# A change to a kernel

A Trainium2 kernel in raw Bass. Each change is traced through the code before it is run; then its result is given, and at the end why.

## The inputs

From the reference program:

~~~python
kernel_name = 'mk_seq_postln_d2_jaxref_r8_2f73bf'
~~~

The reference program's inputs, by name, type and shape:

~~~text
L0_attn_x: float32 [4, 1024, 128]
L0_attn_w_qkv: float32 [128, 384]
L0_attn_b_qkv: float32 [384]
L0_attn_w_proj: float32 [128, 128]
L0_attn_b_proj: float32 [128]
L0_ffn_Wr: float32 [128, 8]
L0_ffn_br: float32 [8]
L0_ffn_W1: float32 [8, 128, 512]
L0_ffn_b1: float32 [8, 512]
L0_ffn_W2: float32 [8, 512, 128]
L0_ffn_b2: float32 [8, 128]
L1_attn_Wq: float32 [128, 128]
L1_attn_bq: float32 [128]
L1_attn_Wk: float32 [128, 128]
L1_attn_bk: float32 [128]
L1_attn_Wv: float32 [128, 128]
L1_attn_bv: float32 [128]
L1_attn_Wo: float32 [128, 128]
L1_attn_bo: float32 [128]
L1_ffn_router_w: float32 [32, 128]
L1_ffn_router_bias: float32 [32]
L1_ffn_gate_w: float32 [32, 128, 128]
L1_ffn_up_w: float32 [32, 128, 128]
L1_ffn_down_w: float32 [32, 128, 128]
L1_ffn_sgate_w: float32 [512, 128]
L1_ffn_sup_w: float32 [512, 128]
L1_ffn_sdown_w: float32 [128, 512]
~~~

## The kernel

This version passes the check below. Parts that the changes do not touch are left out, as marked.

~~~python
import numpy as np
from contextlib import ExitStack
import concourse.bass as bass
from concourse import mybir
fp32 = mybir.dt.float32
bf16 = mybir.dt.bfloat16
i32 = mybir.dt.int32
u32 = mybir.dt.uint32
ALU = mybir.AluOpType
ACT = mybir.ActivationFunctionType
AX = mybir.AxisListType
P = 128
BATCH, SEQ, C = 4, 1024, 128
N = BATCH * SEQ
TILES = N // P
TB = SEQ // P
HALF = 512
HEADS, HD = 16, 8
EPS = 1e-5
STEPS_A, STEPS_QKV, STEPS_PROJECTION = 4, 5, 2
E0, H0, K0 = 8, 512, 2
CAP = int(np.ceil(1.2 * N / E0))
SLOTS0 = -(-CAP // P) * P
ROWS0 = E0 * SLOTS0
E1, H1, K1 = 32, 128, 4
TILES1 = N * K1 // P + E1
ROWS1 = TILES1 * P
CLEARS1 = 4
HS = H1 * K1
WIDE = C + 1
OUT_OF_RANGE = 1.0e6
GH = 4
STEPS = BATCH * HEADS // GH
# ... lines 34 to 40 left out
class Order:
    def __init__(self, engine, sem, base=0):
        self.engine, self.sem, self.base, self.count = engine, sem, base, 0
    def done(self, instruction):
        self.count += 1
        instruction.then_inc(self.sem, 1)
        self.engine.wait_ge(self.sem, self.base + self.count)
def repeat(engine, times):
    def run(body):
        body(0)
# ... lines 51 to 56 stand in the diff
class Mem:
    def __init__(self, nc, ctx):
        self.nc, self.ctx = nc, ctx
    def sb(self, name, shape, dt=fp32):
        return self.ctx.enter_context(self.nc.sbuf_tensor(name, shape, dt))
    def sem(self, name):
        return self.ctx.enter_context(self.nc.semaphore(name))
def tiles(i, n=TB):
    return bass.ds(i * n, n)
def stage_setup(nc, G, I):
    with ExitStack() as ctx:
        M = Mem(nc, ctx)
        filled, shaped = M.sem("filled"), M.sem("shaped")
        with nc.Block() as block:
            @block.gpsimd
            def _(pool):
                pool.memset(G.ident[:], 0.0).then_inc(filled, 1)
                pool.memset(G.ones[:], 1.0).then_inc(filled, 1)
                pool.memset(G.before[:], 1.0).then_inc(filled, 1)
                pool.memset(G.minus_half[:], -0.5).then_inc(filled, 1)
                pool.memset(G.blank[:, 0:C], 0.0).then_inc(filled, 1)
                pool.memset(G.blank[:, C:WIDE], OUT_OF_RANGE).then_inc(filled, 1)
# ... lines 79 to 87 left out
                pool.affine_select(out=G.before[:], in_=G.before[:], compare_op=ALU.is_gt, fill=0.0,
                                   base=0, pattern=[[1, P]], channel_multiplier=-1).then_inc(shaped, 1)
                pool.wait_ge(shaped, 2)
def emit_clear(engine, dst, value, cleared):
    rows, width = dst.shape
    each = rows // P
# ... lines 94 to 99 stand in the diff
    dve.memset(var_eps[:, 0:1], 0.0)
    for t in range(TB - 1):
# ... lines 102 to 107 stand in the diff
        last = dve.tensor_scalar(out_tile(t), y(t), mv[:, t, 0:1], rstd[:, t:t + 1],
                                 ALU.subtract, ALU.mult)
    return last
# ... lines 111 to 122 stand in the diff
                in_=G.x_wide[:, t, :], in_offset=None, bounds_check=last_row,
                oob_is_err=False).then_inc(scattered, 16)
    pool.wait_ge(scattered, choices * TILES * 16)
def stage_linear_attention(nc, G, I):
    NORMED = 0
# ... lines 128 to 130 left out
    with ExitStack() as ctx:
        M = Mem(nc, ctx)
# ... lines 133 to 136 left out
        xT = M.sb("xT_in", [P, SEQ])
# ... lines 138 to 143 left out
        y, x_new = M.sb("y_rows", [P, TB, C]), M.sb("x_new", [P, TB, C])
        xT_new = M.sb("xT_new", [P, SEQ])
        stats, mv = M.sb("stats", [P, TB, 6]), M.sb("mv", [P, TB, 2])
        var_eps, rstd = M.sb("var_eps", [P, TB]), M.sb("rstd", [P, TB])
# ... lines 148 to 153 left out
        att_done, attT_psum, attT_done = M.sem("att_done"), M.sem("attT_psum"), M.sem("attT_done")
        y_done, y_taken = M.sem("y_done"), M.sem("y_taken")
        xb_done = M.sem("xb_done")
        norm_done, xT_psum, xT_copied = M.sem("norm_done"), M.sem("xT_psum"), M.sem("xT_copied")
        logits_psum, logits_done, x_kept = M.sem("logits_psum"), M.sem("logits_done"), M.sem("x_kept")
        front_steps, ones_set = M.sem("front_steps"), M.sem("ones_set")
        B = G.bank
# ... lines 161 to 308 left out
                def _(i):
                    wait_past(pool, y_taken, i * 2)
                    pool.tensor_tensor(x_bias[:], G.x_rows[:, tiles(i), :],
                                       bproj[:, None, :].to_broadcast([P, TB, C]), ALU.add).then_inc(xb_done, 1)
                    emit_norm_pool(pool, G, NORMED + i, var_eps, rstd)
# ... lines 314 to 388 left out
        self.E, self.K, self.G = experts, chosen, G
# ... lines 390 to 402 left out
        self.row = M.sb(name + "_row", [P, TILES])
# ... lines 404 to 422 left out
        last = dve.tensor_tensor(R.onehot[:, k], R.G.iota_e[:, None, 0:R.E].to_broadcast([P, TILES, R.E]),
                                 R.across(R.top_at_f[:, :, k]), ALU.is_equal)
# ... lines 425 to 444 left out
        last = dve.tensor_copy(R.by_expert[:, :, c * per:c * per + w],
                               total_bank[c][:, 0:w * R.E].rearrange("p (t e) -> p e t", e=R.E))
# ... lines 447 to 452 left out
        last = dve.tensor_tensor(R.position[:, c * per:c * per + w, :],
                                 before_bank[c][:, 0:w * R.E].rearrange("p (t e) -> p t e", e=R.E),
                                 R.by_expert[:, :, c * per:c * per + w].rearrange("p e t -> p t e"), ALU.add)
# ... lines 456 to 462 left out
        M = Mem(nc, ctx)
        R = Router(M, G, E0, K0, "r0")
        gate = M.sb("gate_of", [P, TILES, E0])
# ... lines 466 to 469 left out
        count, tried, spread = M.sb("count", [P, 3]), M.sb("tried", [P, 3]), M.sb("spread", [P, E0])
# ... lines 471 to 474 left out
        loaded, gateT_psum, cnt_in, cnt_out = M.sem("loaded"), M.sem("gateT_psum"), M.sem("cnt_in"), M.sem("cnt_out")
        gate_done, found_done, limit_psum, vec_loop = M.sem("gate_done"), M.sem("found_done"), M.sem("limit_psum"), M.sem("vec_loop")
        above_done, above_psum = M.sem("above_done"), M.sem("above_psum")
        B = G.bank
# ... lines 479 to 481 left out
            def _(sp):
                sp.dma_start(same_expert[:], I["c_same_expert"]).then_inc(loaded, 16)
                sp.dma_start(first_of[:], I["c_first_of"]).then_inc(loaded, 16)
                sp.dma_start(R.goes_on[:].rearrange("p e t -> p (e t)"),
                             I["c_goes_on"][:, 0:E0 * TILES].to_broadcast([P, E0 * TILES])).then_inc(loaded, 16)
            @block.scalar
            def _(act):
                emit_exp(act, R)
# ... lines 490 to 558 left out
def stage_experts0(nc, G, I):
# ... lines 560 to 563 left out
    with ExitStack() as ctx:
        M = Mem(nc, ctx)
        two = range(2)
        w1 = [M.sb(f"w1_{u}", [P, H0]) for u in two]
        w2 = [M.sb(f"w2_{u}", [P, HC, C]) for u in two]
        b1 = [M.sb(f"b1_{u}", [P, HC]) for u in two]
# ... lines 570 to 576 stand in the diff
        scattered, w_here = M.sem("scattered"), [M.sem(f"w_here{u}") for u in two]
        rows_here, y_kept = [M.sem(f"rows_here{u}") for u in two], [M.sem(f"y_kept{u}") for u in two]
        xT_psum, xT_done, h_psum, h_done = M.sem("xT_psum"), M.sem("xT_done"), M.sem("h_psum"), M.sem("h_done")
        y_psum, y_done = M.sem("y_psum"), M.sem("y_done")
        B = G.bank
        with nc.Block() as block:
# ... lines 583 to 589 stand in the diff
                        pool.indirect_dma_start(
                            out=G.expert_out0, out_offset=bass.IndirectOffsetOnAxis(ap=place[e % 2][:, t:t + 1], axis=0),
                            in_=y[e % 2][:, t, :], in_offset=None, bounds_check=K0 * N - 1,
# ... lines 593 to 596 left out
            def _(sp):
                @repeat(sp, E0 // 2)
                def _(i):
                    for u in two:
                        e = i * 2 + u
                        wait_past(sp, y_psum, i * 2 + u - 1)
# ... lines 603 to 606 left out
                        sp.dma_start(b2[u][:], I["b2"][bass.ds(e, 1), :].to_broadcast([P, C])).then_inc(w_here[u], 16)
                        sp.wait_ge(scattered, TILES * K0 * 16)
# ... lines 609 to 640 left out
            def _(act):
                @repeat(act, E0 // 2)
                def _(i):
                    for u in two:
# ... lines 645 to 650 left out
                        for c in range(HC):
                            act.wait_ge(h_psum, i * 2 * HC + u * HC + c + 1)
                            for n, (a, b) in enumerate(PARTS):
                                last = act.activation(hT[:, c, a:b], B[2 + 2 * (c % 2) + n][:, 0:b - a], ACT.Silu,
                                                      bias=b1[u][:, c:c + 1])
                            last.then_inc(h_done, 1)
            @block.vector
            def _(dve):
                @repeat(dve, E0 // 2)
                def _(i):
                    for u in two:
                        dve.wait_ge(y_psum, i * 2 + u + 1)
                        wait_past(dve, y_kept[u], i * (ST * 16))
                        dve.wait_ge(rows_here[u], i * 16 + 16)
                        dve.tensor_copy(place[u][:], rows[u][:, :, C]).then_inc(place_done, 1)
                        for n, (a, b) in enumerate(PARTS):
                            k = (b - a) // P
                            last = dve.tensor_tensor(y[u][:, a // P:b // P, :], B[6 + n][:, 0:b - a].rearrange("p (s c) -> p s c", c=C),
                                                     b2[u][:, None, :].to_broadcast([P, k, C]), ALU.add)
                        last.then_inc(y_done, 1)
def emit_combine_load(sp, b, got, here, expert_out, choices):
# ... lines 672 to 684 stand in the diff
    order_a.done(engine_a.tensor_copy(parts[1], rest))
    return engine_a.tensor_tensor(parts[2], rest, parts[1], ALU.subtract)
def stage_qkv(nc, G, I):
    GROUPS = HEADS // GH
    NORMED = 1 * BATCH
    with ExitStack() as ctx:
        M = Mem(nc, ctx)
        w_q, w_k, w_v = M.sb("wq_sb", [P, C]), M.sb("wk_sb", [P, C]), M.sb("wv_sb", [P, C])
        b_q, b_k, b_v = M.sb("bq1_sb", [P, 1]), M.sb("bk1_sb", [P, 1]), M.sb("bv1_sb", [P, C])
        x_new, xT = M.sb("qx_new", [P, TB, C]), M.sb("qxT", [P, SEQ])
        got, y = M.sb("got", [P, K0, TB, C]), M.sb("combined", [P, TB, C])
        got_here = M.sem("got_here")
# ... lines 697 to 703 stand in the diff
        norm_done, xT_psum, xT_done, x_kept = M.sem("norm_done"), M.sem("xT_psum"), M.sem("xT_done"), M.sem("x_kept")
        proj, qk_full = [M.sem("q_psum"), M.sem("k_psum")], [M.sem("q_full_done"), M.sem("k_full_done")]
        v_psum, v_done, v_kept = M.sem("v_psum"), M.sem("v_done"), M.sem("v_kept")
        part_done, rest_done, parts_kept = [M.sem("q_part"), M.sem("k_part")], [M.sem("q_rest_s"), M.sem("k_rest_s")], M.sem("parts_kept")
        B = G.bank
        with nc.Block() as block:
            @block.sync
            def _(sp):
                for dst, name in ((w_q, "Wq"), (w_k, "Wk"), (w_v, "Wv"), (b_q, "bq"), (b_k, "bk")):
# ... lines 713 to 735 stand in the diff
            @block.gpsimd
            def _(pool):
# ... lines 738 to 743 stand in the diff
                pe.wait_ge(weights, 6 * 16)
                @repeat(pe, BATCH)
                def _(i):
                    pe.wait_ge(norm_done, i + 1)
                    for t in range(TB):
                        mm = pe.transpose(B[t // 4][:, (t % 4) * P:(t % 4 + 1) * P], x_new[:, t, :], G.ident[:])
                        if t % 4 == 3:
                            mm.then_inc(xT_psum, 1)
                    for s, w in enumerate((w_q, w_k)):
                        for c in range(2):
                            if s == 0:
                                pe.wait_ge(xT_done, i * 2 + c + 1)
# ... lines 756 to 765 left out
            def _(act):
                @repeat(act, BATCH)
                def _(i):
                    wait_past(act, v_psum, i * 2)
                    for c in range(2):
                        act.wait_ge(xT_psum, i * 2 + c + 1)
                        act.activation(xT[:, c * HALF:(c + 1) * HALF], B[c][:], ACT.Copy).then_inc(xT_done, 1)
                    for s in range(2):
                        act.wait_ge(qk_full[s], i * 2 + 2)
                        wait_past(act, parts_kept, i * 96)
# ... lines 776 to 799 stand in the diff
                        if t % 4 == 0:
                            dve.wait_ge(v_psum, i * 2 + t // 4 + 1)
# ... lines 802 to 814 stand in the diff
        for seg in range(qt // 4 + 1):
            width = min(HALF, (qt + 1) * P - seg * HALF)
            heads = max(1, min(GH, HALF // width))
# ... lines 818 to 825 left out
BUFS = 3
# ... lines 827 to 854 left out
    count = lambda n: sum(map(len, schedule(*flags(n))))
# ... lines 856 to 873 left out
def stage_attention(nc, G, I):
    W4 = GH * SEQ
    with ExitStack() as ctx:
        M = Mem(nc, ctx)
# ... lines 878 to 892 left out
        order_sem, rows_done, neg_done = M.sem("order"), M.sem("rows_done"), M.sem("neg_done")
        PS, B = G.psum, G.bank
# ... lines 895 to 897 left out
        def emit_load(sp, s):
# ... lines 899 to 902 left out
            for j in range(3):
                sp.dma_start(qa[s.buf][j * HD * 3:(j + 1) * HD * 3].rearrange("r h n -> r (h n)"),
                             q.rearrange("o i (d h) n -> (o d) i (h n)", d=HD)).then_inc(here[s.buf], 16)
# ... lines 906 to 919 left out
                             max_parts[:, r, :]).then_inc(max_here[s.buf], 16)
# ... lines 921 to 928 stand in the diff
                pool.memset(maxima[:], -3.0e38).then_inc(preset, 1)
# ... lines 930 to 932 left out
                pool.affine_select(out=mask_q[:], in_=mask_q[:], compare_op=ALU.is_ge, fill=MASKED,
# ... lines 934 to 939 stand in the diff
                    sp.dma_start(qa[b][ALIBI_AT:ALIBI_AT + 3].rearrange("r h n -> r (h n)"),
# ... lines 941 to 944 left out
                def body(s, base, odd, flags):
                    first, more, more2 = flags
                    if more2:
                        if not first:
                            sp.wait_ge(pv, s.n * Q)
                            sp.wait_ge(ones_here, BUFS * 16)
                        emit_load(sp, s.next(2))
                    if more:
                        emit_max_rows(sp, s.next())
                run_steps(sp, body)
            @block.tensor
            def _(pe):
# ... lines 957 to 959 left out
                def emit_small(number, odd, s, what):
                    kind, ahead, u = what
# ... lines 962 to 1116 left out
                def body(s, base, odd, flags):
                    order = Order(dve, order_sem, before + 5 + (s.n - 1) * PER if not flags[0] else before)
                    n = 0
                    for slot in schedule(*flags):
                        for what in slot:
                            emit_small(base + n, (odd + n) % 2, s, what, order)
                            n += 1
                    assert order.count == (5 if flags[0] else PER if flags[1] else 2), order.count
# ... lines 1125 to 1128 left out
def stage_projection(nc, G, I):
    GROUPS = HEADS // GH
    NORMED = 2 * BATCH
    with ExitStack() as ctx:
        M = Mem(nc, ctx)
# ... lines 1134 to 1136 left out
        x_bias, y, x_new, xT = M.sb("p_bias", [P, TB, C]), M.sb("p_y", [P, TB, C]), M.sb("p_new", [P, TB, C]), M.sb("p_xT", [P, SEQ])
        stats, mv = M.sb("p_stats", [P, TB, 6]), M.sb("p_mv", [P, TB, 2])
        var_eps, rstd = M.sb("p_var_eps", [P, TB]), M.sb("p_rstd", [P, TB])
        weights = M.sem("weights")
        att_fixed, attT_psum, attT_done = M.sem("att_fixed"), M.sem("attT_psum"), M.sem("attT_done")
        y_psum, y_taken, xb_done = M.sem("y_psum"), M.sem("y_taken"), M.sem("xb_done")
        norm_done, x_kept, xT_psum, xT_done = M.sem("norm_done"), M.sem("x_kept"), M.sem("xT_psum"), M.sem("xT_done")
        logits_psum, logits_done, xT_kept = M.sem("logits_psum"), M.sem("logits_done"), M.sem("xT_kept")
        B = G.bank
        with nc.Block() as block:
            @block.sync
            def _(sp):
                sp.dma_start(w_o[:], I["Wo"]).then_inc(weights, 16)
                sp.dma_start(b_o[:], I["bo"].to_broadcast([P, C])).then_inc(weights, 16)
                sp.dma_start(w_r[:], I["Wr1"]).then_inc(weights, 16)
                sp.dma_start(b_r[:], I["br1"].to_broadcast([P, E1])).then_inc(weights, 16)
                @repeat(sp, BATCH)
                def _(i):
                    sp.wait_ge(norm_done, i + 1)
                    sp.dma_start(G.x_rows[:, tiles(i), :], x_new[:]).then_inc(x_kept, 16)
                    sp.wait_ge(xT_done, i * 2 + 2)
                    sp.dma_start(G.xT[:, bass.ds(i * SEQ, SEQ)], xT[:]).then_inc(xT_kept, 16)
                sp.wait_ge(x_kept, BATCH * 16)
                sp.wait_ge(xT_kept, BATCH * 16)
            @block.gpsimd
            def _(pool):
                pool.wait_ge(weights, 4 * 16)
                @repeat(pool, BATCH)
                def _(i):
                    wait_past(pool, y_taken, i * 2)
                    pool.tensor_tensor(x_bias[:], G.x_rows[:, tiles(i), :],
                                       b_o[:, None, :].to_broadcast([P, TB, C]), ALU.add).then_inc(xb_done, 1)
                    emit_norm_pool(pool, G, NORMED + i, var_eps, rstd)
# ... lines 1170 to 1180 stand in the diff
                    wait_past(pe, y_taken, i * 2)
                    for t in range(TB):
                        if t % 4 == 0:
                            pe.wait_ge(attT_done, i * 2 + t // 4 + 1)
                        mm = pe.matmul(B[2 + t // 4][:, (t % 4) * C:(t % 4 + 1) * C], attT[:, t * P:(t + 1) * P],
# ... lines 1186 to 1237 stand in the diff
    with ExitStack() as ctx:
        M = Mem(nc, ctx)
        R = Router(M, G, E1, K1, "r1")
        w_g, w_u, w_d = M.sb("sg_sb", [P, HS]), M.sb("su_sb", [P, HS]), M.sb("sd_sb", [P, HC, C])
        silu, hT = [M.sb(f"s_silu{u}", [P, HALF]) for u in range(2)], M.sb("s_hT", [P, HC, HALF])
# ... lines 1243 to 1249 stand in the diff
        before_bank, total_bank = [B[0], B[1]], [B[2], B[3]]
        with nc.Block() as block:
            @block.sync
            def _(sp):
                sp.dma_start(R.goes_on[:].rearrange("p e t -> p (e t)"),
                             I["c_goes_on"].to_broadcast([P, E1 * TILES])).then_inc(loaded, 16)
                sp.dma_start(w_g[:], I["sg"]).then_inc(loaded, 16)
                sp.dma_start(w_u[:], I["su"]).then_inc(loaded, 16)
                sp.dma_start(w_d[:], I["sd"]).then_inc(loaded, 16)
                sp.dma_start(G.w_gu[:], I["gu"]).then_inc(experts_loaded, 16)
                sp.dma_start(G.w_down[:], I["down"]).then_inc(experts_loaded, 16)
                sp.wait_ge(experts_loaded, 32)
            @block.gpsimd
# ... lines 1263 to 1269 stand in the diff
                pe.wait_ge(expert_done, 1)
                for c in range(2):
                    mm = pe.matmul(B[0][0:1, c * P:(c + 1) * P], expert_f[:, c:c + 1], G.ident[:],
                                   start=(c == 0), stop=True, skip_group_check=True)
                mm.then_inc(expert_psum, 1)
                pe.wait_ge(loaded, 4 * 16)
# ... lines 1276 to 1294 left out
            def _(act):
                emit_exp(act, R)
                @repeat(act, HALVES)
                def _(i):
                    for c in range(HC):
                        act.wait_ge(gu_psum, i * HC + c + 1)
                        if c < 2:
                            wait_past(act, h_done, i * HC)
                        else:
                            wait_past(act, h_done, i * HC + c - 1)
                        act.activation(silu[c % 2][:], B[4 + 2 * (c % 2)], ACT.Silu).then_inc(silu_done, 1)
# ... lines 1306 to 1335 left out
                def _(i):
                    for c in range(HC):
                        dve.wait_ge(silu_done, i * HC + c + 1)
                        wait_past(dve, y_psum, i)
                        dve.tensor_tensor(hT[:, c, :], B[5 + 2 * (c % 2)], silu[c % 2][:], ALU.mult).then_inc(h_done, 1)
                    dve.wait_ge(y_psum, i + 1)
                    dve.tensor_tensor(G.acc[:, bass.ds(i * 4, 4), :], B[1].rearrange("p (t n) -> p t n", t=4),
                                      G.x_rows[:, bass.ds(i * 4, 4), :], ALU.add).then_inc(acc_done, 1)
def stage_experts1(nc, G, I):
    FT, RING = 4, 4
    GROUPS = TILES1 // FT
    with ExitStack() as ctx:
        M = Mem(nc, ctx)
# ... lines 1349 to 1351 left out
        place, place_done = M.sb("g_place", [P, TILES1], u32), M.sem("place_done")
        xT = [M.sb(f"g_xT{u}", [P, FT * P]) for u in two]
# ... lines 1354 to 1356 left out
        xT_psum, xT_done, gu_psum, silu_done, h_done = M.sem("xT_psum"), M.sem("xT_done"), M.sem("gu_psum"), M.sem("silu_done"), M.sem("h_done")
        hT_psum, hT_done, y_psum, y_done = M.sem("hT_psum"), M.sem("hT_done"), M.sem("y_psum"), M.sem("y_done")
        B = G.bank
# ... lines 1360 to 1373 left out
            def _(sp):
                def load(n, v):
                    if not isinstance(n, int) or n >= RING:
                        sp.wait_ge(xT_psum, n - RING + 1)
                        sp.wait_ge(place_done, n - RING + 1)
                    sp.dma_start(rows[v][:], G.sorted1[bass.ds(n * (FT * P), FT * P), :]
                                 .rearrange("(s p) c -> p s c", p=P)).then_inc(here[v], 16)
                rolled(sp, load, RING, 0)
# ... lines 1382 to 1457 left out
                def body(n, v):
                    u = v % 2
                    if not isinstance(n, int) or n + 1 < GROUPS:
                        copy_xT(n + 1, 1 - u)
                    act.wait_ge(gu_psum, n + 1)
                    if not isinstance(n, int) or n >= 2:
                        act.wait_ge(h_done, n - 1)
                    act.activation(silu[u][:], GU(u)[:, :, 0, :], ACT.Silu).then_inc(silu_done, 1)
# ... lines 1466 to 1500 left out
            def _(pool):
                for n in range(GROUPS):
                    pool.wait_ge(y_done, n + 1)
                    for t in range(FT):
                        pool.indirect_dma_start(
                            out=G.expert_out1, out_offset=bass.IndirectOffsetOnAxis(ap=place[:, n * FT + t:n * FT + t + 1], axis=0),
                            in_=y[n % RING][:, t, :], in_offset=None, bounds_check=K1 * N - 1,
                            oob_is_err=False).then_inc(kept[n % RING], 16)
                for v in range(RING):
                    pool.wait_ge(kept[v], GROUPS // RING * FT * 16)
def stage_combine1(nc, G, I, out):
    NORMED = 3 * BATCH
    with ExitStack() as ctx:
        M = Mem(nc, ctx)
        two = range(2)
        got = [M.sb(f"f_got{u}", [P, K1, TB, C]) for u in two]
        y, x_new = M.sb("f_y", [P, TB, C]), [M.sb(f"f_new{u}", [P, TB, C]) for u in two]
        stats, mv = M.sb("f_stats", [P, TB, 6]), M.sb("f_mv", [P, TB, 2])
        var_eps, rstd = M.sb("f_var_eps", [P, TB]), M.sb("f_rstd", [P, TB])
        got_here = [M.sem(f"f_got_here{u}") for u in two]
        norm_done, stored = M.sem("norm_done"), [M.sem(f"stored{u}") for u in two]
        with nc.Block() as block:
# ... lines 1523 to 1535 stand in the diff
                                            lambda t: x_new[b % 2][:, t, :])
                    last.then_inc(norm_done, 1)
            @block.sync
            def _(sp):
                for b in two:
                    emit_combine_load(sp, b, got[b], got_here[b], G.expert_out1, K1)
                for b in range(BATCH):
                    sp.wait_ge(norm_done, b + 1)
                    sp.dma_start(out[b].rearrange("(t p) c -> p t c", p=P), x_new[b % 2][:]).then_inc(stored[b % 2], 16)
                    if b + 2 < BATCH:
                        emit_combine_load(sp, b + 2, got[b % 2], got_here[b % 2], G.expert_out1, K1)
                for u in two:
                    sp.wait_ge(stored[u], BATCH // 2 * 16)
class Shared:
    pass
def build(nc, I, out, upto=99):
    G = Shared()
    with ExitStack() as ctx:
        M = Mem(nc, ctx)
        G.psum = ctx.enter_context(nc.psum_tensor("psum", [P, 8, HALF], fp32))
        G.bank = [G.psum[:, b, :] for b in range(8)]
        G.x_wide = M.sb("x_rows", [P, TILES, WIDE])
        G.x_rows = G.x_wide[:, :, 0:C]
        G.blank = M.sb("blank", [P, WIDE])
# ... lines 1560 to 1566 stand in the diff
        G.k_steps = nc.dram_tensor("k_steps", [STEPS, 3, GH * HD, SEQ], bf16, kind="Internal").ap()
        G.v_steps = nc.dram_tensor("v_steps", [STEPS, P, TB * GH * (HD + 1)], fp32, kind="Internal").ap()
        G.sorted0 = nc.dram_tensor("sorted0", [ROWS0, WIDE], fp32, kind="Internal").ap()
        G.sorted1 = nc.dram_tensor("sorted1", [ROWS1, WIDE], fp32, kind="Internal").ap()
        G.expert_out1 = nc.dram_tensor("expert_out1", [K1 * N, C], fp32, kind="Internal").ap()
        G.expert_out0 = nc.dram_tensor("expert_out0", [K0 * N, C], fp32, kind="Internal").ap()
        G.iota_e, G.iota_p = M.sb("iota_e", [P, E1]), M.sb("iota_p", [P, 2])
        G.logits0 = M.sb("logits0", [P, TILES, E0])
# ... lines 1575 to 1578 left out
        G.gate0 = M.sb("gate0", [P, TILES, K0])
        G.to_row0 = M.sb("to_row0", [P, TILES, K0], u32)
# ... lines 1581 to 1584 left out
        G.att_steps = M.sb("att_steps", [P, STEPS * 2, 4, GH * HD])
# ... lines 1586 to 1589 left out
        G.xT = M.sb("xT_all", [P, N])
        G.logits1 = M.sb("logits1", [P, TILES, E1])
        stage_projection(nc, G, I)
        G.gate1, G.to_row1 = M.sb("gate1", [P, TILES, K1]), M.sb("to_row1", [P, TILES, K1], u32)
        G.tile_expert = M.sb("tile_expert", [1, 2 * P], i32)
        G.acc = M.sb("acc", [P, TILES, C])
        G.w_gu, G.w_down = M.sb("w_gu", [P, E1 * 2 * H1]), M.sb("w_down", [P, E1 * C])
# ... lines 1597 to 1603 left out
    parts = []
    for _ in range(3):
# ... lines 1606 to 1641 left out
    I = {k[3:]: nc.dram_tensor(k, a.shape, mybir.dt.from_np(a.dtype), kind="ExternalInput").ap()
         for k, a in arrays.items()}
# ... lines 1644 to 1647 left out
~~~

## The check

Each version is built for the chip and then run in the instruction-level simulator with its race detector on. The run must end, and the outputs must be finite and agree with the reference within bounds. A version can fail by a data race, a semaphore race, a deadlock, NaN or inf, wrong values, a read of memory that it has not written, or a refusal by the build. The simulator fills memory that was never written with NaN and refuses most reads of bytes that still belong to an earlier tile.

## Change 1, to the kernel above

~~~diff
--- before.py
+++ after.py
@@ -51,6 +51,12 @@
         with engine.Fori(1, times) as i:
             body(i)
     return run
+def one_ahead(engine, ahead, rest):
+    ahead(0)
+    rest(0, True)
+    with engine.Fori(1, BATCH - 1) as i:
+        rest(i, True)
+    rest(BATCH - 1, False)
 def wait_past(engine, sem, count):
     if not isinstance(count, int) or count > 0:
         engine.wait_ge(sem, count)
@@ -94,6 +100,9 @@
     return engine.dma_start(dst.rearrange("(p s) c -> p s c", s=each),
                             value[:, None, :].to_broadcast([P, each, width])).then_inc(cleared, 16)
 def emit_norm_vector(dve, G, order, i, y, stats, mv, var_eps, rstd, out_tile):
+    emit_norm_moments(dve, G, order, y, stats, mv, var_eps)
+    return emit_norm_scale(dve, G, i, y, mv, rstd, out_tile)
+def emit_norm_moments(dve, G, order, y, stats, mv, var_eps):
     for t in range(TB - 1):
         dve.bn_stats(stats[:, t, :], y(t))
     order.done(dve.bn_stats(stats[:, TB - 1, :], y(TB - 1)))
@@ -102,6 +111,7 @@
         dve.bn_aggr(mv[:, t, :], stats[:, t, :])
     order.done(dve.bn_aggr(mv[:, TB - 1, :], stats[:, TB - 1, :]))
     dve.tensor_scalar(var_eps[:], mv[:, :, 1], EPS, None, ALU.add).then_inc(G.var_ready, 1)
+def emit_norm_scale(dve, G, i, y, mv, rstd, out_tile):
     dve.wait_ge(G.rstd_ready, i + 1)
     last = None
     for t in range(TB):
@@ -111,12 +121,12 @@
 def emit_norm_pool(pool, G, i, var_eps, rstd):
     pool.wait_ge(G.var_ready, i + 1)
     pool.tensor_tensor(rstd[:], var_eps[:], G.minus_half[:, 0:TB], ALU.pow).then_inc(G.rstd_ready, 1)
-def emit_scatter(pool, G, to_row, choices, sorted_rows, last_row, placed, scattered):
+def emit_scatter(pool, G, to_row, choices, sorted_rows, last_row, scattered, before):
     for k in range(choices):
         if k:
             pool.wait_ge(scattered, k * TILES * 16)
-        pool.tensor_copy(G.x_wide[:, :, C], G.place_of[:, k, :]).then_inc(placed, 1)
-        pool.wait_ge(placed, k + 1)
+        pool.tensor_copy(G.x_wide[:, :, C], G.place_of[:, k, :]).then_inc(G.placed, 1)
+        pool.wait_ge(G.placed, before + k + 1)
         for t in range(TILES):
             pool.indirect_dma_start(
                 out=sorted_rows, out_offset=bass.IndirectOffsetOnAxis(ap=to_row[:, t, k:k + 1], axis=0),
@@ -570,7 +580,7 @@
         b2 = [M.sb(f"b2_{u}", [P, C]) for u in two]
         rows = [M.sb(f"rows_{u}", [P, ST, WIDE]) for u in two]
         place = [M.sb(f"place_{u}", [P, ST], u32) for u in two]
-        placed, place_done = M.sem("placed"), M.sem("place_done")
+        place_done = M.sem("place_done")
         xT = [M.sb(f"exT_{u}", [P, SLOTS0]) for u in two]
         hT = M.sb("hT", [P, HC, SLOTS0])
         y = [M.sb(f"ey_{u}", [P, ST, C]) for u in two]
@@ -583,7 +593,7 @@
             @block.gpsimd
             def _(pool):
                 pool.wait_ge(G.cleared, 2 * 16)
-                emit_scatter(pool, G, G.to_row0, K0, G.sorted0, ROWS0 - 1, placed, scattered)
+                emit_scatter(pool, G, G.to_row0, K0, G.sorted0, ROWS0 - 1, scattered, 0)
                 for e in range(E0):
                     pool.wait_ge(y_done, e + 1)
                     for t in range(ST):
@@ -672,13 +682,18 @@
     for k in range(choices):
         sp.dma_start(got[:, k], expert_out[bass.ds(b * SEQ + k * N, SEQ), :]
                      .rearrange("(t p) c -> p t c", p=P)).then_inc(here, 16)
-def emit_combine(dve, order, b, got, gate, choices, x, y):
-    for k in range(choices):
-        last = dve.tensor_tensor(got[:, k], got[:, k], gate[:, tiles(b), k:k + 1].to_broadcast([P, TB, C]), ALU.mult)
+def emit_product(engine, b, got, gate, k):
+    return engine.tensor_tensor(got[:, k], got[:, k], gate[:, tiles(b), k:k + 1].to_broadcast([P, TB, C]), ALU.mult)
+def emit_combine(dve, order, b, got, gate, choices, x, y, others):
+    for k in range(choices - choices // 2):
+        last = emit_product(dve, b, got, gate, k)
     order.done(last)
+    order.done(dve.tensor_tensor(y, got[:, 0], x, ALU.add))
     for k in range(1, choices):
-        order.done(dve.tensor_tensor(got[:, 0], got[:, 0], got[:, k], ALU.add))
-    order.done(dve.tensor_tensor(y, got[:, 0], x, ALU.add))
+        if k == choices - choices // 2:
+            others()
+        last = dve.tensor_tensor(y, y, got[:, k], ALU.add)
+        order.done(last)
 def emit_split(engine_a, order_a, x, parts, rest):
     order_a.done(engine_a.tensor_copy(parts[0], x))
     order_a.done(engine_a.tensor_tensor(rest, x, parts[0], ALU.subtract))
@@ -697,7 +712,7 @@
         stats, mv = M.sb("qstats", [P, TB, 6]), M.sb("qmv", [P, TB, 2])
         var_eps, rstd = M.sb("qvar_eps", [P, TB]), M.sb("qrstd", [P, TB])
         qk = [M.sb("q_full", [P, SEQ]), M.sb("k_full", [P, SEQ])]
-        rest = [M.sb("q_rest", [P, SEQ]), M.sb("k_rest", [P, SEQ])]
+        rest_of = [M.sb("q_rest", [P, SEQ]), M.sb("k_rest", [P, SEQ])]
         parts = [M.sb("q_parts", [P, 3, SEQ], bf16), M.sb("k_parts", [P, 3, SEQ], bf16)]
         v_rows = M.sb("v_rows", [P, GROUPS, TB, GH, HD + 1])
         weights, ones_set = M.sem("weights"), M.sem("ones_set")
@@ -713,23 +728,24 @@
                     sp.dma_start(dst[:], I[name]).then_inc(weights, 16)
                 sp.dma_start(b_v[:], I["bv"].to_broadcast([P, C])).then_inc(weights, 16)
                 emit_combine_load(sp, 0, got, got_here, G.expert_out0, K0)
-                def body(i, more):
+                def ahead(i):
                     sp.wait_ge(norm_done, i + 1)
+                    sp.dma_start(G.x_rows[:, tiles(i), :], x_new[:]).then_inc(x_kept, 16)
+                def rest(i, more):
                     if more:
+                        sp.wait_ge(G.var_ready, NORMED + i + 1)
                         emit_combine_load(sp, i + 1, got, got_here, G.expert_out0, K0)
-                    sp.dma_start(G.x_rows[:, tiles(i), :], x_new[:]).then_inc(x_kept, 16)
                     sp.wait_ge(v_done, i * TB + TB)
                     sp.dma_start(G.v_steps[bass.ds(i * GROUPS, GROUPS)].rearrange("g p n -> p g n"),
                                  v_rows[:].rearrange("p g t h e -> p g (t h e)")).then_inc(v_kept, 16)
-                    for s, store in enumerate((G.q_steps, G.k_steps)):
-                        for j in range(3):
+                    for j in range(3):
+                        for s, store in enumerate((G.q_steps, G.k_steps)):
                             sp.wait_ge(part_done[s], i * 3 + j + 1)
                             sp.dma_start(store[bass.ds(i * GROUPS, GROUPS), j], parts[s][:, j, :])\
                               .then_inc(parts_kept, 16)
-                body(0, True)
-                with sp.Fori(1, BATCH - 1) as i:
-                    body(i, True)
-                body(BATCH - 1, False)
+                        if j == 1 and more:
+                            ahead(i + 1)
+                one_ahead(sp, ahead, rest)
                 sp.wait_ge(x_kept, BATCH * 16)
                 sp.wait_ge(v_kept, BATCH * 16)
                 sp.wait_ge(parts_kept, BATCH * 6 * 16)
@@ -738,6 +754,8 @@
                 pool.memset(v_rows[:], 1.0).then_inc(ones_set, 1)
                 @repeat(pool, BATCH)
                 def _(i):
+                    pool.wait_ge(got_here, i * (K0 * 16) + K0 * 16)
+                    emit_product(pool, i, got, G.gate0, 1).then_inc(G.product_done, 1)
                     emit_norm_pool(pool, G, NORMED + i, var_eps, rstd)
             @block.tensor
             def _(pe):
@@ -776,24 +794,33 @@
                         act.activation(parts[s][:, 0, :], qk[s][:], ACT.Copy).then_inc(part_done[s], 1)
                     for s in range(2):
                         act.wait_ge(rest_done[s], i + 1)
-                        act.activation(parts[s][:, 1, :], rest[s][:], ACT.Copy).then_inc(part_done[s], 1)
+                        act.activation(parts[s][:, 1, :], rest_of[s][:], ACT.Copy).then_inc(part_done[s], 1)
             @block.vector
             def _(dve):
                 dve.wait_ge(weights, 6 * 16)
                 dve.wait_ge(ones_set, 1)
-                @repeat(dve, BATCH)
-                def _(i):
+                row = lambda t: y[:, t, :]
+                def moments(i):
                     order = Order(dve, G.steps, BATCH * STEPS_A + i * STEPS_QKV)
                     dve.wait_ge(got_here, i * (K0 * 16) + K0 * 16)
-                    emit_combine(dve, order, i, got, G.gate0, K0, G.x_rows[:, tiles(i), :], y[:])
+                    emit_combine(dve, order, i, got, G.gate0, K0, G.x_rows[:, tiles(i), :], y[:],
+                                 lambda: dve.wait_ge(G.product_done, i + 1))
+                    emit_norm_moments(dve, G, order, row, stats, mv, var_eps)
+                    assert order.count == STEPS_QKV
+                def scale(i):
                     wait_past(dve, x_kept, i * 16)
-                    last = emit_norm_vector(dve, G, order, NORMED + i, lambda t: y[:, t, :], stats, mv, var_eps, rstd,
-                                            lambda t: x_new[:, t, :])
-                    last.then_inc(norm_done, 1)
-                    for s, (bias, scale) in enumerate(((b_q, float(1 / np.sqrt(np.float32(HD)))), (b_k, 1.0))):
+                    wait_past(dve, xT_psum, i * 2)
+                    emit_norm_scale(dve, G, NORMED + i, row, mv, rstd, lambda t: x_new[:, t, :]).then_inc(norm_done, 1)
+                def ahead(i):
+                    moments(i)
+                    scale(i)
+                def rest(i, more):
+                    if more:
+                        moments(i + 1)
+                    for s, (bias, factor) in enumerate(((b_q, float(1 / np.sqrt(np.float32(HD)))), (b_k, 1.0))):
                         for c in range(2):
                             dve.wait_ge(proj[s], i * 2 + c + 1)
-                            dve.tensor_scalar(qk[s][:, c * HALF:(c + 1) * HALF], B[2 + 2 * s + c][:], bias[:], scale,
+                            dve.tensor_scalar(qk[s][:, c * HALF:(c + 1) * HALF], B[2 + 2 * s + c][:], bias[:], factor,
                                               ALU.add, ALU.mult).then_inc(qk_full[s], 1)
                     wait_past(dve, v_kept, i * 16)
                     for t in range(TB):
@@ -802,13 +829,15 @@
                         dve.tensor_tensor(v_rows[:, :, t, :, 0:HD],
                                           B[6 + t // 4][:, (t % 4) * P:(t % 4 + 1) * P].rearrange("p (g h e) -> p g h e", g=GROUPS, h=GH),
                                           b_v[:].rearrange("p (g h e) -> p g h e", g=GROUPS, h=GH), ALU.add).then_inc(v_done, 1)
+                    if more:
+                        scale(i + 1)
                     for s in range(2):
                         dve.wait_ge(part_done[s], i * 3 + 1)
-                        dve.tensor_tensor(rest[s][:], qk[s][:], parts[s][:, 0, :], ALU.subtract).then_inc(rest_done[s], 1)
+                        dve.tensor_tensor(rest_of[s][:], qk[s][:], parts[s][:, 0, :], ALU.subtract).then_inc(rest_done[s], 1)
                     for s in range(2):
                         dve.wait_ge(part_done[s], i * 3 + 2)
-                        dve.tensor_tensor(parts[s][:, 2, :], rest[s][:], parts[s][:, 1, :], ALU.subtract).then_inc(part_done[s], 1)
-                    assert order.count == STEPS_QKV
+                        dve.tensor_tensor(parts[s][:, 2, :], rest_of[s][:], parts[s][:, 1, :], ALU.subtract).then_inc(part_done[s], 1)
+                one_ahead(dve, ahead, rest)
 def max_units():
     units = []
     for qt in range(TB):
@@ -921,8 +950,6 @@
         with nc.Block() as block:
             @block.gpsimd
             def _(pool):
-                for q in range(CLEARS1):
-                    emit_clear(pool, G.sorted1[q * (ROWS1 // CLEARS1):(q + 1) * (ROWS1 // CLEARS1)], G.blank[:], G.cleared)
                 pool.memset(ident_b[:], 0.0).then_inc(preset, 1)
                 pool.memset(mask_q[:], 0.0).then_inc(preset, 1)
                 pool.memset(mask_k[:], 0.0).then_inc(preset, 1)
@@ -934,6 +961,8 @@
                                    base=0, pattern=[[-1, P]], channel_multiplier=1).then_inc(masks, 1)
                 pool.affine_select(out=mask_k[:], in_=mask_k[:], compare_op=ALU.is_ge, fill=MASKED,
                                    base=0, pattern=[[1, P]], channel_multiplier=-1).then_inc(masks, 1)
+                for q in range(CLEARS1):
+                    emit_clear(pool, G.sorted1[q * (ROWS1 // CLEARS1):(q + 1) * (ROWS1 // CLEARS1)], G.blank[:], G.cleared)
             @block.sync
             def _(sp):
                 for b in range(BUFS):
@@ -1170,11 +1199,11 @@
             @block.tensor
             def _(pe):
                 pe.wait_ge(weights, 4 * 16)
-                @repeat(pe, BATCH)
-                def _(i):
+                def ahead(i):
                     pe.wait_ge(att_fixed, i + 1)
-                    wait_past(pe, xT_done, i * 2)
                     for t in range(TB):
+                        if t % 4 == 0:
+                            wait_past(pe, attT_done, i * 2)
                         mm = pe.transpose(B[t // 4][:, (t % 4) * P:(t % 4 + 1) * P], att[:, t].rearrange("p g e -> p (g e)"), G.ident[:])
                         if t % 4 == 3:
                             mm.then_inc(attT_psum, 1)
@@ -1186,52 +1215,74 @@
                                        w_o[:], start=(t % 4 == 0), stop=True, skip_group_check=True)
                         if t % 4 == 3:
                             mm.then_inc(y_psum, 1)
+                def rest(i, more):
+                    if more:
+                        ahead(i + 1)
                     pe.wait_ge(norm_done, i + 1)
+                    wait_past(pe, xT_done, i * 2)
                     for t in range(TB):
-                        mm = pe.transpose(B[t // 4][:, (t % 4) * P:(t % 4 + 1) * P], x_new[:, t, :], G.ident[:])
+                        mm = pe.transpose(B[6 + t // 4][:, (t % 4) * P:(t % 4 + 1) * P], x_new[:, t, :], G.ident[:])
                         if t % 4 == 3:
                             mm.then_inc(xT_psum, 1)
-                    pe.wait_ge(xT_done, i * 2 + 2)
                     wait_past(pe, logits_done, i)
                     for t in range(TB):
+                        if t % 4 == 0:
+                            pe.wait_ge(xT_done, i * 2 + t // 4 + 1)
                         mm = pe.matmul(B[4][:, t * E1:(t + 1) * E1], xT[:, t * P:(t + 1) * P], w_r[:],
                                        start=(t == 0), stop=True, skip_group_check=True)
                     mm.then_inc(logits_psum, 1)
+                one_ahead(pe, ahead, rest)
             @block.scalar
             def _(act):
-                @repeat(act, BATCH)
-                def _(i):
+                def ahead(i):
                     wait_past(act, attT_psum, i * 2)
                     act.activation(att[:].rearrange("p t g e -> p g t e"),
                                    G.att_steps[:, bass.ds(i * 2 * GROUPS, 2 * GROUPS)].rearrange("p (g c) t e -> p g (c t) e", c=2),
                                    ACT.Copy).then_inc(att_fixed, 1)
+                    wait_past(act, y_psum, i * 2)
                     for c in range(2):
                         act.wait_ge(attT_psum, i * 2 + c + 1)
                         act.activation(attT[:, c * HALF:(c + 1) * HALF], B[c], ACT.Copy).then_inc(attT_done, 1)
+                def rest(i, more):
+                    if more:
+                        ahead(i + 1)
                     wait_past(act, xT_kept, i * 16)
                     wait_past(act, logits_psum, i)
                     for c in range(2):
                         act.wait_ge(xT_psum, i * 2 + c + 1)
-                        act.activation(xT[:, c * HALF:(c + 1) * HALF], B[c], ACT.Copy).then_inc(xT_done, 1)
+                        act.activation(xT[:, c * HALF:(c + 1) * HALF], B[6 + c], ACT.Copy).then_inc(xT_done, 1)
+                one_ahead(act, ahead, rest)
             @block.vector
             def _(dve):
                 dve.wait_ge(weights, 4 * 16)
-                @repeat(dve, BATCH)
-                def _(i):
+                row = lambda t: y[:, t, :]
+                def moments(i):
                     order = Order(dve, G.steps, BATCH * (STEPS_A + STEPS_QKV) + i * STEPS_PROJECTION)
+                    wait_past(dve, norm_done, i)
                     dve.wait_ge(xb_done, i + 1)
                     for c in range(2):
                         dve.wait_ge(y_psum, i * 2 + c + 1)
                         dve.tensor_tensor(y[:, 4 * c:4 * c + 4, :], B[2 + c].rearrange("p (t n) -> p t n", t=4),
                                           x_bias[:, 4 * c:4 * c + 4, :], ALU.add).then_inc(y_taken, 1)
                     dve.wait_ge(y_taken, i * 2 + 2)
+                    emit_norm_moments(dve, G, order, row, stats, mv, var_eps)
+                    assert order.count == STEPS_PROJECTION
+                def scale(i):
                     wait_past(dve, x_kept, i * 16)
-                    last = emit_norm_vector(dve, G, order, NORMED + i, lambda t: y[:, t, :], stats, mv, var_eps, rstd, lambda t: x_new[:, t, :])
-                    last.then_inc(norm_done, 1)
+                    wait_past(dve, xT_psum, i * 2)
+                    emit_norm_scale(dve, G, NORMED + i, row, mv, rstd, lambda t: x_new[:, t, :]).then_inc(norm_done, 1)
+                def ahead(i):
+                    moments(i)
+                    scale(i)
+                def rest(i, more):
+                    if more:
+                        moments(i + 1)
                     dve.wait_ge(logits_psum, i + 1)
                     dve.tensor_tensor(G.logits1[:, tiles(i), :], B[4][:, 0:TB * E1].rearrange("p (t e) -> p t e", e=E1),
                                       b_r[:, None, :].to_broadcast([P, TB, E1]), ALU.add).then_inc(logits_done, 1)
-                    assert order.count == STEPS_PROJECTION
+                    if more:
+                        scale(i + 1)
+                one_ahead(dve, ahead, rest)
 def stage_route1(nc, G, I):
     HC = HS // P
     HALVES = N // HALF
@@ -1243,7 +1294,7 @@
         tiles_i, tiles_f = M.sb("tiles_i", [P, E1], i32), M.sb("tiles_f", [P, E1])
         ends, starts = M.sb("ends", [P, E1]), M.sb("starts", [P, E1])
         compared, expert_f = M.sb("cmp", [P, E1]), M.sb("expert_f", [P, 2])
-        loaded, placed, rows_ready, scattered = M.sem("loaded"), M.sem("placed"), M.sem("rows_ready"), M.sem("scattered")
+        loaded, rows_ready, scattered = M.sem("loaded"), M.sem("rows_ready"), M.sem("scattered")
         expert_done, expert_psum, experts_loaded = M.sem("expert_done"), M.sem("expert_psum"), M.sem("experts_loaded")
         gu_psum, silu_done, h_done, y_psum, acc_done = M.sem("gu_psum"), M.sem("silu_done"), M.sem("h_done"), M.sem("y_psum"), M.sem("acc_done")
         B = G.bank
@@ -1263,7 +1314,7 @@
             def _(pool):
                 pool.wait_ge(rows_ready, 1)
                 pool.wait_ge(G.cleared, (2 + CLEARS1) * 16)
-                emit_scatter(pool, G, G.to_row1, K1, G.sorted1, ROWS1 - 1, placed, scattered)
+                emit_scatter(pool, G, G.to_row1, K1, G.sorted1, ROWS1 - 1, scattered, K0)
             @block.tensor
             def _(pe):
                 emit_count_tensor(pe, R, 1, R.member, before_bank, total_bank)
@@ -1523,13 +1574,17 @@
             @block.gpsimd
             def _(pool):
                 for b in range(BATCH):
+                    pool.wait_ge(got_here[b % 2], (b // 2 + 1) * K1 * 16)
+                    for k in range(K1 // 2, K1):
+                        emit_product(pool, b, got[b % 2], G.gate1, k).then_inc(G.product_done, 1)
                     emit_norm_pool(pool, G, NORMED + b, var_eps, rstd)
             @block.vector
             def _(dve):
                 order = Order(dve, G.steps, BATCH * (STEPS_A + STEPS_QKV + STEPS_PROJECTION))
                 for b in range(BATCH):
                     dve.wait_ge(got_here[b % 2], (b // 2 + 1) * K1 * 16)
-                    emit_combine(dve, order, b, got[b % 2], G.gate1, K1, G.acc[:, tiles(b), :], y[:])
+                    emit_combine(dve, order, b, got[b % 2], G.gate1, K1, G.acc[:, tiles(b), :], y[:],
+                                 lambda: dve.wait_ge(G.product_done, BATCH + (b + 1) * (K1 // 2)))
                     if b >= 2:
                         dve.wait_ge(stored[b % 2], 16)
                     last = emit_norm_vector(dve, G, order, NORMED + b, lambda t: y[:, t, :], stats, mv, var_eps, rstd,
@@ -1560,7 +1615,7 @@
         G.ident, G.ones, G.before = M.sb("ident", [P, P]), M.sb("ones_sb", [P, P]), M.sb("before", [P, P])
         G.place_of = M.sb("place_of", [P, K1, TILES])
         G.var_ready, G.rstd_ready = M.sem("var_ready"), M.sem("rstd_ready")
-        G.steps = M.sem("steps")
+        G.steps, G.placed, G.product_done = M.sem("steps"), M.sem("placed"), M.sem("product_done")
         G.cleared = M.sem("cleared")
         G.minus_half = M.sb("minus_half", [P, TILES])
         G.q_steps = nc.dram_tensor("q_steps", [STEPS, 3, GH * HD, SEQ], bf16, kind="Internal").ap()
~~~

### Trace

1. Hunks in order.
- `one_ahead`: ahead(0), rest(0), Fori 1..2, rest(3, False).
- Norm split into moments and scale.
- `emit_scatter`: shared `G.placed`, base `before` (0, then K0).
- `emit_product`, `emit_combine`: upper half of the products moves to pool, sums go into `y`; `G.product_done`.
- qkv: `rest_of` rename; sp split, `got` reload behind `G.var_ready`, stores reordered; pool product; dve split.
- attention: `sorted1` clears move after the masks.
- projection: pe, act and dve split; x transposes move to B[6], B[7].
- combine1: pool products k=2,3.

2. `G.placed`. experts0 waits 1, 2; route1 waits `K0 + k + 1` = 3..6. Each increment is followed by its own wait on pool, and the counts continue correctly.

3. Counts. qkv `emit_combine` with K0=2: one for the product, one for `y = got0 + x`, one for k=1, plus 2 in moments = 5 = STEPS_QKV. Projection moments = 2 = STEPS_PROJECTION. `product_done` ends qkv at 4; combine1 waits 4+(b+1)*2 = 6, 8, 10, 12, and pool adds 2 per b. All agree.

4. Which batch does the reload wait cover? The line in sp rest(i) is `sp.wait_ge(G.var_ready, NORMED + i + 1)`, then the load of batch i+1 into the single `got`. With NORMED=4, moments(i) brings `var_ready` to 4+i+1. So rest(0) waits 5, which moments(0) gives after its `order.done` chain, including the read of `got[:, 1]` behind `product_done` 1. The readers of batch i are finished. Can value 6 arrive unordered? moments(1) needs `got_here` 64, which needs this load. Closed.

5. `got_here` for pool and dve: waits 32, 64, 96, 128, always the full pair, and the next pair is issued only after `var_ready`. Pool writes `got[:, 1]` while dve writes `got[:, 0]`: disjoint. GpSimd touches SBUF only, so the operands are legal.

6. qkv sp order. ahead(0) waits `norm_done` 1 and stores x; rest(0) loads got(1), waits `v_done` 8, then j=0 waits `part_done[s]` 1, j=1 waits 2, ahead(1) waits `norm_done` 2, j=2 waits 3. dve rest(0): moments(1) needs got(1), already issued; qk(0), v(0), then scale(1) needs `x_kept` 16, `xT_psum` 2 and `rstd_ready` 6, all reachable, and gives `norm_done` 2 before the parts. No cycle. On trip 1 act waits `parts_kept` 96, issued in sp rest(0) after part 3, which dve gives at the end of rest(0). In rest(1) dve needs got(2), issued at the start of sp rest(1). Trip 3 skips the lookahead; totals are 64, 64, 384.

7. `x_kept` waits in qkv: scale(1) waits 16, and the second store needs `norm_done` 2, which scale(1) itself gives. Only one store can be in flight. `x_new` is guarded from pe by `wait_past(dve, xT_psum, i * 2)`.

8. Does qkv moments(i+1) overwrite `y` while scale(i) still reads it? On dve, scale(0) is followed directly by moments(1): wait `got_here` 64, product, `order.done`, then the write `y = got0 + x`. Projection adds `wait_past(dve, norm_done, i)` for this; qkv does not. The old code had sp wait `norm_done` i+1 before the reload. For i=0, sp still runs ahead(0) first, with `sp.wait_ge(norm_done, 1)`, then issues got(1), so `got_here` 64 follows scale(0). For later trips ahead(i+1) sits in rest(i), before rest(i+1) loads got(i+2). So moments(i+2) follows scale(i+1) through `got_here`. The same chain covers `mv` and `var_eps`. `rstd`: pool rewrites it after `var_ready`, which comes later in that chain.

9. `qk` reuse in qkv: dve writes qk(1) in rest(1) after waiting `part_done` 2, so act's read of qk(0) is done. dve's own read in the subtract gave `rest_done`, act waited on it before part 2, and dve waited for that. Closed. `parts[s][:, 2]` of trip 1 follows act's `parts_kept` 96 through `part_done` 4.

10. pe in qkv now starts transposes(1) into B0, B1 earlier, once `norm_done` 2 arrives. It waited `xT_done` 1, 2 on trip 0, so act's reads are over. Are B2..B5 free for proj(1)? `norm_done` 2 comes after dve's qk reads in dve queue order, and act waited on `qk_full` 2 on trip 0 before giving `xT_done` 3, which pe waits for. B6, B7: scale(1) is queued after the v reads, and `v_done` 8 is never waited on by dve before it. Chain through act: trip 1 `xT_done` 3 follows `rest_done` 1, whose dve instruction also queues behind them. The Trainium skill, "PSUM — Partial Sum Buffer", gives the VectorE queue as strict FIFO. pe's v matmul lines (756 to 765) are left out, so any `v_done` wait there cannot be checked.

11. Projection pe. ahead(i) waits `attT_done` i*2 before writing B0, B1. B2, B3 are behind `y_taken` i*2. rest(i) waits `norm_done` i+1 and `xT_done` i*2 before B6, B7. B4 waits `logits_done` i; t=0 waits `xT_done` 2i+1 and t=4 waits 2i+2, matching the halves read. `start=(t == 0)` is unchanged, and ahead(i+1) writes other banks.

12. Projection act. ahead(1) waits `attT_psum` 2 before rewriting `att`, and `y_psum` 2 before rewriting `attT`. rest waits `xT_kept` and `logits_psum` before `xT`. No cycle: act ahead(1) needs pe ahead(0) only. pe ahead(1) needs `y_taken` 2 from moments(0). act ahead(2) precedes the xT(1) copy and needs pe ahead(2), which follows logits(0), itself needing xT(0), already issued.

13. Projection dve and pool. Pool: `x_bias`(0), then waits `var_ready` 9, gives rstd(0), then waits `y_taken` 2 and writes `x_bias`(1). dve: moments(0), scale(0), moments(1) with `norm_done` 1, `xb_done` 2, `y_psum` 3, 4. Then `logits_psum` 1 and scale(1), with `x_kept` 16 and `xT_psum` 2. Can `y_taken` pass the pool's target unordered? Value 3 needs `xb_done` 2, given after that wait. sp's wait `norm_done` 1 precedes `x_kept` 16, which precedes value 2. `xT_done` 3 needs `xT_kept` 16. The `G.x_rows` read of batch i+1 and store of batch i hit different tiles.

14. combine1. Pool waits `got_here[b % 2]` 64, 64, 128, 128. The reload of got[b%2] follows `norm_done` b+1, after dve waited for both products. Does the `y` write of b+1 race scale(b)? It follows `order.done` on the products, a later dve instruction, as the old first write of `y` followed such waits; only two increments can meet `product_done` 6, since pool's next products wait behind `var_ready`. Summation order changes by rounding only.

15. Clears. Still 4 DMAs on `G.cleared`; route1 waits (2+4)*16 = 96. `G.blank` is unchanged.

16. Forecast. No deadlock, count mismatch or unordered access follows from the printed lines. The riskiest new access is the early rewrite of `y` and `got` in qkv moments(i+1), closed by `sp.wait_ge(norm_done, i + 1)` and the `var_ready` wait ahead of the reload. The B6, B7 reuse in step 10 stays the residual risk. A pass is expected.

Verdict before the run: it passes the check (chance of passing: 66 in 100).

### Result

The version passed the check.

## Why change 1 passed

A near version failed with a data race:

~~~text
RaceCondition: Single-core race (core 0)
WRITE(p_y) without proper synchronization with prior op READ(p_y) which is DVE instruction #1455, but this WRITE is only synchronized with DVE instructions through #1454.
Prior Instruction I-7295 : DVE TensorScalarPtr wait:S[rstd_ready]>=9 out=[dt.float32@p_new_set:[[1024, 128], [1, 128]]] in=[dt.float32@p_y_set:[[1024, 128], [1, 128]], dt.float32@p_mv_set:[[16, 128], [1, 1]], dt.float32@p_rstd_set:[[8, 128], [1, 1]]] op0=AluOpType.subtract reverse0=False op1=AluOpType.mult reverse1=False apply_transpose=False is_tensor_scalar_addr=False is_scalar_tensor_tensor=False is_tensor_tensor_scan=False negate_second_output=False 
[cut]
~~~

From that version to this one (the hunks that bear on the fault; 12 others are left out):

~~~diff
--- before.py
+++ after.py
@@ -1259,4 +1259,5 @@
                 def moments(i):
                     order = Order(dve, G.steps, BATCH * (STEPS_A + STEPS_QKV) + i * STEPS_PROJECTION)
+                    wait_past(dve, norm_done, i)
                     dve.wait_ge(xb_done, i + 1)
                     for c in range(2):
~~~

The most exposed place is `y` (`p_y`) in `stage_projection`. `one_ahead` puts `moments(i + 1)` behind `scale(i)` on dve, so the add into `y[:, 4 * c:4 * c + 4, :]` follows the `tensor_scalar` reads of `y(t)`. The line `wait_past(dve, norm_done, i)` orders them, because the last instruction of `emit_norm_scale` increments `norm_done`.

The near version lacks that line. Its message names I-7295, which reads `p_y`, `p_mv` and `p_rstd` and waits `rstd_ready>=9`. With `NORMED = 2 * BATCH` = 8, this is `scale(0)`. The writing instruction is cut off, but the only printed writes of `p_y` are the adds in `moments`, and the next one after `scale(0)` is the first add of `moments(1)`. Its other waits, `xb_done` 2 and `y_psum` 3, descend from `var_ready` 9 and `y_taken` 2, both given before `scale(0)`.

Before change 1, pe waited `norm_done` ahead of the next batch's matmuls, so `y_psum` carried the order. pe's `ahead(i + 1)` now comes before that wait.

The rule that the message points to: a dve write over bytes that an earlier dve instruction reads needs a wait or an explicit drain between them, and queue order is not counted. The Trainium skill, "VectorE: DVE Perf Modes", measures stale data only for same-engine read-after-write; this write-after-read on a chip is not run.

The trace in hindsight. Steps 8 and 13 decided it: step 8 named `wait_past(dve, norm_done, i)` as the guard of `y` and found the qkv equivalent through sp's `norm_done` wait. Step 16 ranked qkv riskiest; the near run failed in projection.

Step 12 is false in "act ahead(1) needs pe ahead(0) only": it also waits `attT_psum` 3 and 4, given by pe ahead(1). No cycle follows, since those transposes need only `att_fixed` 2 and `attT_done` 2.

Step 10 left a doubt over left-out pe lines for B[6], B[7]. The pass settles that doubt for the simulator only.

To carry over. When a loop is pipelined one batch ahead over single buffers, check for each buffer which wait ordered the next batch's write after this batch's last read, including pairs on the same engine. An order that arrived through another engine's semaphore is lost once that engine's work moves ahead of its wait.
